# A change to a kernel

A Trainium2 kernel in raw Bass. Each change is traced through the code before it is run; then its result is given, and at the end why.

## The inputs

From the reference program:

~~~python
kernel_name = 'mk_adj_resnorm_d2_adj_r2_c0c3eb'
_drawn_inputs = setup_inputs
def setup_inputs(seed: int=0):
    np.random.seed(seed)
    _w = jnp.asarray
    def _rec_inputs():
        import jax
        import jax.numpy as jnp
        _gk = jax.random.key(seed)
        x = -8.776e-05 + 1 * jax.random.normal(jax.random.fold_in(_gk, 1), (4096, 128), jnp.float32)
        _a = jax.random.bernoulli(jax.random.fold_in(_gk, 2), 0.000976562, (4096, 4096))
        _a = jnp.logical_or(_a, jnp.eye(4096, dtype=bool))
        _af = _a.astype(jnp.float32)
        _af = _af * jax.random.uniform(jax.random.fold_in(_gk, 3), (4096, 4096), jnp.float32, 0.05, 1)
        adj = _af
        return (x, adj)
    x, adj = _rec_inputs()
    def _L0_gnn_setup():
        import jax, jax.numpy as jnp
        import numpy as np
        N = 10000
        D = 128
        F = 128
        K = F // 8
        key = jax.random.key(seed)
        k1, k2, k3, k4, k5 = jax.random.split(key, 5)
        h = jax.random.normal(k1, (N, D), dtype=jnp.float32)
        adj = jax.random.uniform(k2, (N, N), dtype=jnp.float32)
        W1 = jax.random.normal(k3, (D, K), dtype=jnp.float32) * 0.05
        W2 = jax.random.normal(k4, (K, D, F), dtype=jnp.float32) * 0.05
        b = jax.random.normal(k5, (K, F), dtype=jnp.float32) * 0.05
        return {'h': h, 'adj': adj, 'W1': W1, 'W2': W2, 'b': b}
    _L0_gnn_all = _L0_gnn_setup()
    _L0_gnn_in = {k: v for k, v in _L0_gnn_all.items() if k in ('W1', 'W2', 'b')}
    del _L0_gnn_all
    def _L1_gnn_setup():
        import jax, jax.numpy as jnp
        import numpy as np
        N = 4096
        D = 128
        CUTOFF = 1.0
        MU = 1.0
        SIGMA = 0.5
        def sensitivity(r, mu, sigma):
            return jnp.exp(-(1.0 / r - 1.0 / mu) ** 2 / (2.0 * sigma * sigma))
        key = jax.random.key(seed)
        k_z, k_d, k_w = jax.random.split(key, 3)
        z = jax.random.normal(k_z, (N, D), dtype=jnp.float32)
        dist_matrix = jax.random.uniform(k_d, (N, N), dtype=jnp.float32) * 2.0 + 0.05
        W = jax.random.normal(k_w, (D, D), dtype=jnp.float32)
        B = jnp.zeros((D,), dtype=jnp.float32)
        return {'z': z, 'dist_matrix': dist_matrix, 'W': W, 'B': B}
    _L1_gnn_all = _L1_gnn_setup()
    _L1_gnn_in = {k: v for k, v in _L1_gnn_all.items() if k in ('W', 'B')}
    del _L1_gnn_all
    return {'x': x, 'adj': adj, 'L0_gnn_W1': _L0_gnn_in['W1'], 'L0_gnn_W2': _L0_gnn_in['W2'], 'L0_gnn_b': _L0_gnn_in['b'], 'L1_gnn_W': _L1_gnn_in['W'], 'L1_gnn_B': _L1_gnn_in['B']}
def setup_inputs(seed=0):
    import zlib
    import numpy as np
    out = dict(_drawn_inputs(seed))
    spreads = {'L1_gnn_B': (0.0, 0.592)}
    factors = {}
    for name, (base, spread) in spreads.items():
        noise = np.random.default_rng([zlib.crc32(name.encode()), seed]).standard_normal(out[name].shape)
        drawn = base * np.exp(spread * noise) if base else spread * noise
        out[name] = jnp.asarray(drawn.astype(out[name].dtype))
    for name, factor in factors.items():
        out[name] = (out[name] * factor).astype(out[name].dtype)
    return out
~~~

## The kernel

This version passes the check below.

~~~python
from contextlib import ExitStack
import concourse.bass as bass
from concourse import mybir
F32 = mybir.dt.float32
F32R = mybir.dt.float32r
ALU = mybir.AluOpType
ACT = mybir.ActivationFunctionType
P = 128
CH = 4
BW = CH * P
EPS = 1e-5
TINY = 2.0 ** -60
SCALE_STEP = 0
ACT_ROUNDS = (0, 2, 4, 6)
VECTOR_SPLITS = (0, 1, 2, 3, 4, 5, 6, 7)
RING = 4
LAG = 3
LEAD = 1
SPLIT_LEAD = 3
ROW_LEAD = 5
COL_LEAD = 3
L1_BANKS = 4
EARLY = 5
TAIL_LAG = 2
MEAN_LAG = 1
SQUARE_LAG = 2
SCALE_LAG = 3
def at_least(engine, semaphore, count):
    if not isinstance(count, int) or count > 0:
        engine.wait_ge(semaphore, count)
def block_of(tensor, index):
    return tensor[:, bass.ds(index * BW, BW)]
def gnn_kernel(nc, adjT, xT, W1, W1T, W2, b0, W, B, outT):
    NB = adjT.shape[0]
    K = W1.shape[1]
    D = xT.shape[0]
    N = NB * BW
    KG = CH
    QUARTERS = K // KG
    HALF = CH // 2
    GROUPS = HALF * QUARTERS
    STEPS = HALF * (K + 1)
    FOLDS = HALF * (K.bit_length() - 1)
    assert D == P and xT.shape[1] == N and NB % RING == 0 and NB % 2 == 0
    with ExitStack() as ctx:
        def sb(name, shape, dt=F32, stack=ctx):
            return stack.enter_context(nc.sbuf_tensor(name, shape, dt))
        def psum(name, shape, stack=ctx):
            return stack.enter_context(nc.psum_tensor(name, shape, F32))
        def sem(name):
            return ctx.enter_context(nc.semaphore(name))
        x0_hi = sb("x0_hi", [P, NB * CH, P], F32R)
        x0_lo = sb("x0_lo", [P, NB * CH, P], F32R)
        sumT = sb("sumT", [P, N])
        row_in = sb("row_in", [P, RING, CH, BW])
        col_in = sb("col_in", [P, RING, CH, BW])
        wts = sb("wts", [P, RING, CH, BW])
        x_row = sb("x_row", [P, BW])
        W_sb = sb("W_sb", [P, P])
        W1_sb = sb("W1_sb", [P, K])
        W1T_sb = sb("W1T_sb", [K, P])
        b0_sb = sb("b0_sb", [K, P])
        W1b = sb("W1b", [P, P])
        B_sb = sb("B_sb", [P, CH, P])
        mean_w = sb("mean_w", [P, P])
        node = sb("node", [P, 2, CH, K])
        with ExitStack() as first:
            W2_hi = sb("W2_hi", [P, K, P], F32R, first)
            W2_lo = sb("W2_lo", [P, K, P], F32R, first)
            x_in = sb("x_in", [P, 2, BW], F32, first)
            x_hi = sb("x_hi", [P, 2, BW], F32R, first)
            x_lo = sb("x_lo", [P, 2, BW], F32R, first)
            x0_acc = sb("x0_acc", [P, 2, CH, P], F32, first)
            part_acc = sb("part_acc", [P, HALF, 2, P], F32, first)
            prods = sb("prods", [P, HALF, K, P], F32, first)
        adj_hi = sb("adj_hi", [P, 2, CH, BW], F32R)
        adj_lo = sb("adj_lo", [P, 2, CH, BW], F32R)
        y = sb("y", [P, BW])
        yc = sb("yc", [P, BW])
        sq = sb("sq", [P, BW])
        rstd = sb("rstd", [P, BW])
        x1T = sb("x1T", [P, BW])
        msg = sb("msg", [P, CH, P])
        W2_in = wts[:, 0, :, :].rearrange("p c (k f) -> p (c k) f", f=P)
        sq_f = [row_in[:, s, 0, :] for s in range(2)]
        rstd_f = [row_in[:, s, 1, :] for s in range(2)]
        acc_ps = psum("acc_ps", [P, BW])
        mean_ps = psum("mean_ps", [P, BW])
        node_ps = [acc_ps[:, 0:CH * K], mean_ps[:, 0:CH * K]]
        with ExitStack() as first:
            hw_ps = psum("hw_ps", [P, 2, 2, KG, P], first)
        l1_ps = psum("l1_ps", [P, L1_BANKS, BW])
        var_ps = psum("var_ps", [P, BW])
        msg_ps = psum("msg_ps", [P, CH, P])
        mean_f = [mean_ps[:, :], msg_ps[:, :, :].rearrange("p c f -> p (c f)")]
        var_f = [var_ps[:, :], acc_ps[:, :]]
        const_in = sem("const_in")
        w1_in = sem("w1_in")
        w2_in = sem("w2_in")
        x_in_sem = [sem(f"x_in_{s}") for s in range(2)]
        x_row_in = sem("x_row_in")
        row_tile_in = [sem(f"row_tile_in_{s}") for s in range(RING)]
        col_tile_in = [sem(f"col_tile_in_{s}") for s in range(RING)]
        mean_w_filled = sem("mean_w_filled")
        sum_cleared = sem("sum_cleared")
        w1b_made = sem("w1b_made")
        w1b_copied = sem("w1b_copied")
        w2_hi_made = sem("w2_hi_made")
        w2_lo_made = sem("w2_lo_made")
        x_hi_made = sem("x_hi_made")
        x_lo_made = sem("x_lo_made")
        node_made = sem("node_made")
        node_copied = sem("node_copied")
        hw_made = [sem(f"hw_made_{h}") for h in range(2)]
        prods_made = sem("prods_made")
        fold_step = sem("fold_step")
        sum_step = sem("sum_step")
        x0_hi_made = sem("x0_hi_made")
        x0_lo_made = sem("x0_lo_made")
        adj_hi_made = [sem(f"adj_hi_made_{s}") for s in range(2)]
        adj_lo_made = [sem(f"adj_lo_made_{s}") for s in range(2)]
        row_tile_done = sem("row_tile_done")
        acc_done = sem("acc_done")
        y_made = sem("y_made")
        mean_made = sem("mean_made")
        yc_made = sem("yc_made")
        sq_made = sem("sq_made")
        var_made = sem("var_made")
        ln_var_made = sem("ln_var_made")
        rstd_made = sem("rstd_made")
        x1_made = sem("x1_made")
        x1_added = sem("x1_added")
        msg_made = sem("msg_made")
        msg_copied = sem("msg_copied")
        ln_made = sem("ln_made")
        inv_made = sem("inv_made")
        square_made = sem("square_made")
        exp_made = sem("exp_made")
        wts_made = sem("wts_made")
        col_tile_done = sem("col_tile_done")
        sum_added = sem("sum_added")
        out_made = sem("out_made")
        out_stored = sem("out_stored")
        CONSTS = 4 * 16
        def row_tile_count(r, g):
            return 16 * (NB // RING * r + g // RING + 1)
        def numbered(c, u):
            return NB * c + u, u % RING, u % NB, c + u // NB
        def exists(r, g):
            return not isinstance(r, int) or 0 <= NB * r + g < NB * NB
        def is_early(c, u):
            return isinstance(c, int) and NB * c + u < RING
        def tail_tiles(g):
            if g == LAG - 2:
                return list(range(g - LAG, g - TAIL_LAG + 1))
            return [g - (LAG if g < LAG - 2 else TAIL_LAG)]
        def dve_steps(n):
            return KG * (n + 1) + (n + 1) // QUARTERS
        def lo_count(r, g):
            return NB // 2 * r + g // 2 + 1
        block = ctx.enter_context(nc.Block())
        @block.sync
        def _(sp):
            def load_row_tile(r, g):
                at_least(sp, adj_lo_made[g % 2], lo_count(r, g - RING))
                sp.dma_start(row_in[:, g % RING, :, :], adjT[r + g // NB, g % NB]).then_inc(row_tile_in[g % RING], 16)
            def load_col_tile(c, u):
                t, slot, j, col = numbered(c, u)
                at_least(sp, wts_made, t - RING + 1)
                sp.dma_start(col_in[:, slot, :, :], adjT[j, col]).then_inc(col_tile_in[slot], 16)
            def load_x_row(r):
                at_least(sp, y_made, r)
                sp.dma_start(x_row[:, :], block_of(xT, r)).then_inc(x_row_in, 16)
            def load_x(pair, s):
                g = pair * 2 + s
                at_least(sp, x_lo_made, g - 1)
                at_least(sp, node_made, g - 1)
                sp.dma_start(x_in[:, s, :], block_of(xT, g)).then_inc(x_in_sem[s], 16)
            sp.dma_start(W2_in, W2.rearrange("k c f -> c k f")).then_inc(w2_in, 16)
            load_x(0, 0)
            sp.dma_start(W1_sb[:, :], W1).then_inc(w1_in, 16)
            load_x(0, 1)
            sp.dma_start(W1T_sb[:, :], W1T).then_inc(const_in, 16)
            sp.dma_start(b0_sb[:, :], b0).then_inc(const_in, 16)
            sp.dma_start(W_sb[:, :], W).then_inc(const_in, 16)
            sp.dma_start(B_sb[:, :, :], B).then_inc(const_in, 16)
            load_x_row(0)
            for s in range(2):
                load_x(1, s)
            for g in range(RING):
                load_row_tile(0, g)
                load_col_tile(0, g)
            with sp.Fori(2, NB // 2) as pair:
                for s in range(2):
                    load_x(pair, s)
            for g in range(RING, ROW_LEAD):
                load_row_tile(0, g)
            def loads(r):
                if not isinstance(r, int) or 0 < r < NB:
                    load_x_row(r)
                for g in range(NB):
                    if exists(r, g + ROW_LEAD):
                        load_row_tile(r, g + ROW_LEAD)
                    if exists(r - 1, g + COL_LEAD) and not is_early(r - 1, g + COL_LEAD):
                        load_col_tile(r - 1, g + COL_LEAD)
            for r in (0, 1):
                loads(r)
            with sp.Fori(2, NB - 1) as r:
                loads(r)
            for r in (NB - 1, NB):
                loads(r)
            for j in range(NB):
                sp.wait_ge(out_made, j + 1)
                sp.dma_start(block_of(outT, j), block_of(sumT, j)).then_inc(out_stored, 16)
            sp.wait_ge(out_stored, 16 * NB)
        @block.tensor
        def _(pe):
            def node_product(pair, s):
                g = pair * 2 + s
                pe.wait_ge(x_in_sem[s], 16 * (pair + 1))
                at_least(pe, node_copied, g - 1)
                for c in range(CH):
                    mm = pe.matmul(node_ps[s][:, c * K:(c + 1) * K], x_in[:, s, c * P:(c + 1) * P], W1_sb[:, :],
                                   start=True, stop=True)
                mm.then_inc(node_made, 1)
            def hidden(pair, s):
                g = pair * 2 + s
                pe.wait_ge(x_lo_made, g + 1)
                for n in range(GROUPS):
                    for half in range(2):
                        c = HALF * half + n // QUARTERS
                        q = n % QUARTERS
                        if half == 0:
                            at_least(pe, sum_step, (g - int(n < 2)) * STEPS + dve_steps((n - 2) % GROUPS))
                        else:
                            at_least(pe, prods_made, g * GROUPS + n - 1)
                        out = hw_ps[:, half, n % 2, :, :]
                        nodes = slice(c * P, (c + 1) * P)
                        ks = slice(q * KG, (q + 1) * KG)
                        pe.matmul(out, x_hi[:, s, nodes], W2_hi[:, ks, :], start=True, stop=False)
                        pe.matmul(out, x_hi[:, s, nodes], W2_lo[:, ks, :], start=False, stop=False)
                        pe.matmul(out, x_lo[:, s, nodes], W2_hi[:, ks, :], start=False,
                                  stop=True).then_inc(hw_made[half], 1)
            def first_stage(pair, s):
                if not isinstance(pair, int) or pair * 2 + s + 1 < NB:
                    node_product(pair + s, 1 - s)
                hidden(pair, s)
            def row_tile(r, g):
                if g == 0:
                    at_least(pe, y_made, r)
                if isinstance(r, int) and r == 0:
                    pe.wait_ge(x0_lo_made, g + 1)
                pe.wait_ge(adj_lo_made[g % 2], lo_count(r, g))
                for c in range(CH):
                    k, s = g * CH + c, g % 2
                    pe.matmul(acc_ps[:, :], x0_hi[:, k, :], adj_hi[:, s, c, :], start=(g == 0 and c == 0), stop=False)
                    pe.matmul(acc_ps[:, :], x0_lo[:, k, :], adj_hi[:, s, c, :], start=False, stop=False)
                    mm = pe.matmul(acc_ps[:, :], x0_hi[:, k, :], adj_lo[:, s, c, :], start=False, stop=False)
                mm.then_inc(row_tile_done, 1)
            def node_bias(r):
                pe.wait_ge(x_row_in, 16 * (r + 1))
                if isinstance(r, int) and r == 0:
                    pe.wait_ge(w1b_copied, 1)
                pe.matmul(acc_ps[:, :], W1b[:, :], x_row[:, :], start=False, stop=True).then_inc(acc_done, 1)
            def mean(r):
                pe.wait_ge(y_made, r + 1)
                pe.matmul(mean_ps[:, :], mean_w[:, :], y[:, :], start=True, stop=True).then_inc(mean_made, 1)
            def variance(r):
                pe.wait_ge(sq_made, r + 1)
                pe.matmul(var_ps[:, :], mean_w[:, :], sq[:, :], start=True, stop=True).then_inc(var_made, 1)
            def messages(r):
                pe.wait_ge(x1_made, r + 1)
                for c in range(CH):
                    mm = pe.matmul(msg_ps[:, c, :], x1T[:, c * P:(c + 1) * P], W_sb[:, :], start=True, stop=True)
                mm.then_inc(msg_made, 1)
            def col_tile(c, u):
                t, slot, j, col = numbered(c, u)
                if j == 0:
                    pe.wait_ge(msg_copied, col + 1)
                at_least(pe, sum_added, t - L1_BANKS + 1)
                pe.wait_ge(wts_made, t + 1)
                for k in range(CH):
                    mm = pe.matmul(l1_ps[:, j % L1_BANKS, :], msg[:, k, :], wts[:, slot, k, :],
                                   start=(k == 0), stop=(k == CH - 1))
                mm.then_inc(col_tile_done, 1)
            def row(r):
                before = not isinstance(r, int) or r > 0
                for g in range(NB):
                    if before and g == LAG - 1:
                        messages(r - 1)
                    row_tile(r, g)
                    if g == NB - 1:
                        node_bias(r)
                    if exists(r - 1, g - LAG):
                        col_tile(r - 1, g - LAG)
                    if before and g == 0:
                        variance(r - 1)
                    if g == NB - 1:
                        mean(r)
            def tail(g):
                if g == LAG - 1:
                    messages(NB - 1)
                for u in tail_tiles(g):
                    if u < NB:
                        col_tile(NB - 1, u)
                if g == 0:
                    variance(NB - 1)
                i = g - TAIL_LAG - MEAN_LAG
                if 0 <= i < NB:
                    pe.wait_ge(sum_added, NB * (NB - 1) + i + 1)
                    pe.matmul(mean_f[i % 2], mean_w[:, :], block_of(sumT, i),
                              start=True, stop=True).then_inc(mean_made, 1)
                i = g - TAIL_LAG - SCALE_LAG
                if 0 <= i < NB:
                    pe.wait_ge(sq_made, NB + i + 1)
                    pe.matmul(var_f[i % 2], mean_w[:, :], sq_f[i % 2],
                              start=True, stop=True).then_inc(var_made, 1)
            pe.wait_ge(w1_in, 16)
            node_product(0, 0)
            pe.wait_ge(const_in, CONSTS)
            pe.matmul(var_ps[:, 0:P], W1T_sb[:, :], b0_sb[:, :], start=True, stop=True).then_inc(w1b_made, 1)
            pe.wait_ge(w2_lo_made, 1)
            for s in range(2):
                first_stage(0, s)
            with pe.Fori(1, NB // 2 - 1) as pair:
                for s in range(2):
                    first_stage(pair, s)
            for s in range(2):
                first_stage(NB // 2 - 1, s)
            pe.wait_ge(mean_w_filled, 1)
            for r in (0, 1):
                row(r)
            with pe.Fori(2, NB - 1) as r:
                row(r)
            row(NB - 1)
            for g in range(NB + TAIL_LAG + SCALE_LAG):
                tail(g)
        @block.scalar
        def _(act):
            def copy_node(g, s):
                act.wait_ge(node_made, g + 1)
                at_least(act, sum_step, (g - 1) * STEPS)
                at_least(act, prods_made, (g - 1) * GROUPS)
                act.activation(node[:, s, :, :], node_ps[s].rearrange("p (c k) -> p c k", k=K),
                               ACT.Copy).then_inc(node_copied, 1)
            def first_stage(pair, s):
                g = pair * 2 + s
                if not isinstance(pair, int) or g + 1 < NB:
                    copy_node(g + 1, 1 - s)
                act.wait_ge(node_copied, g + 1)
                for n in range(GROUPS):
                    c2, q = n // QUARTERS, n % QUARTERS
                    act.wait_ge(hw_made[1], g * GROUPS + n + 1)
                    if q == 0:
                        at_least(act, fold_step, (g - 1) * FOLDS + (c2 + 1) * FOLDS // HALF)
                    for kk in range(KG):
                        k = q * KG + kk
                        op = act.activation(prods[:, c2, k, :], hw_ps[:, 1, n % 2, kk, :], ACT.Copy,
                                            scale=node[:, s, HALF + c2, k:k + 1])
                    op.then_inc(prods_made, 1)
            def take_ln(c, u):
                t, slot, _, _ = numbered(c, u)
                act.wait_ge(col_tile_in[slot], 16 * (NB // RING * c + u // RING + 1))
                at_least(act, col_tile_done, t - RING + 1)
                act.activation(wts[:, slot, :, :], col_in[:, slot, :, :], ACT.Ln, bias=TINY).then_inc(ln_made, 1)
            def take_inverse(c, u):
                t, slot, _, _ = numbered(c, u)
                act.wait_ge(ln_made, t + 1)
                act.activation(wts[:, slot, :, :], wts[:, slot, :, :], ACT.Exp, scale=-1.0).then_inc(inv_made, 1)
            def take_exp(c, u):
                t, slot, _, _ = numbered(c, u)
                act.wait_ge(square_made, t + 1)
                act.activation(wts[:, slot, :, :], wts[:, slot, :, :], ACT.Exp, bias=-2.0,
                               scale=-2.0).then_inc(exp_made, 1)
            def round_adj(r, g):
                act.wait_ge(row_tile_in[g % RING], row_tile_count(r, g))
                at_least(act, row_tile_done, NB * r + g - 1)
                act.activation(adj_hi[:, g % 2, :, :], row_in[:, g % RING, :, :],
                               ACT.Copy).then_inc(adj_hi_made[g % 2], 1)
            def square(n, into, centred):
                act.wait_ge(yc_made, n + 1)
                act.activation(into, centred, ACT.Square).then_inc(sq_made, 1)
            def inverse_root(n, into, variance):
                act.wait_ge(var_made, n + 1)
                act.activation(into, variance, ACT.Ln, bias=EPS).then_inc(ln_var_made, 1)
                act.wait_ge(ln_var_made, n + 1)
                act.activation(into, into, ACT.Exp, scale=-0.5).then_inc(rstd_made, 1)
            act.preload_act_table_set("natural_log_exp_and_others")
            copy_node(0, 0)
            for s in range(2):
                first_stage(0, s)
            with act.Fori(1, NB // 2 - 1) as pair:
                for s in range(2):
                    first_stage(pair, s)
            for s in range(2):
                first_stage(NB // 2 - 1, s)
            for half in range(2):
                act.wait_ge(hw_made[half], NB * GROUPS)
            for g in range(SPLIT_LEAD):
                if g in ACT_ROUNDS:
                    round_adj(0, g)
            def row(r):
                before = not isinstance(r, int) or r > 0
                for g in range(NB):
                    c, u = (r - 1, g + LEAD) if before else (0, g + LEAD - EARLY)
                    starts = exists(c, u) and not (before and is_early(c, u))
                    if starts:
                        take_ln(c, u)
                    if before and g == 0:
                        inverse_root(r - 1, rstd[:, :], var_ps[:, :])
                    if starts:
                        take_inverse(c, u)
                    if g == NB - 1:
                        square(r, sq[:, :], yc[:, :])
                    if exists(c, u - 1) and not (before and is_early(c, u)):
                        take_exp(c, u - 1)
                    if exists(r, g + SPLIT_LEAD) and (g + SPLIT_LEAD) % NB in ACT_ROUNDS:
                        round_adj(r, g + SPLIT_LEAD)
            def tail(g):
                u = g + LEAD
                if u < NB:
                    take_ln(NB - 1, u)
                if g == 0:
                    inverse_root(NB - 1, rstd[:, :], var_ps[:, :])
                if u < NB:
                    take_inverse(NB - 1, u)
                if u - 1 < NB:
                    take_exp(NB - 1, u - 1)
                i = g - TAIL_LAG - SCALE_LAG
                if 0 <= i < NB:
                    inverse_root(NB + i, rstd_f[i % 2], var_f[i % 2])
            for r in (0, 1):
                row(r)
            with act.Fori(2, NB - 1) as r:
                row(r)
            row(NB - 1)
            for g in range(NB + TAIL_LAG + SCALE_LAG):
                tail(g)
        @block.vector
        def _(dve):
            def round_x(pair, s):
                g = pair * 2 + s
                dve.wait_ge(x_in_sem[s], 16 * (pair + 1))
                for half in range(2):
                    at_least(dve, hw_made[half], (g - 1) * GROUPS)
                dve.tensor_copy(x_hi[:, s, :], x_in[:, s, :]).then_inc(x_hi_made, 1)
                dve.wait_ge(x_hi_made, g + 1)
                dve.tensor_tensor(x_lo[:, s, :], x_in[:, s, :], x_hi[:, s, :], ALU.subtract).then_inc(x_lo_made, 1)
            def sum_over_k(g, s):
                dve.wait_ge(node_copied, g + 1)
                at_least(dve, x0_lo_made, g - 1)
                for n in range(GROUPS):
                    c, q = n // QUARTERS, n % QUARTERS
                    dve.wait_ge(hw_made[0], g * GROUPS + n + 1)
                    for kk in range(KG):
                        k = q * KG + kk
                        acc = part_acc[:, c, k % 2, :]
                        hw = hw_ps[:, 0, n % 2, kk, :]
                        scale = node[:, s, c, k:k + 1]
                        step = g * STEPS + c * (K + 1) + k
                        if k < 2:
                            dve.tensor_scalar(acc, hw, scale, None, ALU.mult).then_inc(sum_step, 1)
                        else:
                            dve.wait_ge(sum_step, step - 1)
                            dve.scalar_tensor_tensor(out=acc, in0=hw, scalar=scale, in1=acc, op0=ALU.mult,
                                                     op1=ALU.add).then_inc(sum_step, 1)
                    if q == QUARTERS - 1:
                        dve.wait_ge(sum_step, g * STEPS + c * (K + 1) + K)
                        dve.tensor_tensor(x0_acc[:, s, c, :], part_acc[:, c, 0, :], part_acc[:, c, 1, :],
                                          ALU.add).then_inc(sum_step, 1)
            def round_x0(g, s):
                dve.wait_ge(sum_step, (g + 1) * STEPS)
                dve.wait_ge(fold_step, (g + 1) * FOLDS)
                dve.tensor_copy(x0_hi[:, bass.ds(g * CH, CH), :], x0_acc[:, s, :, :]).then_inc(x0_hi_made, 1)
                dve.wait_ge(x0_hi_made, g + 1)
                dve.tensor_tensor(x0_lo[:, bass.ds(g * CH, CH), :], x0_acc[:, s, :, :],
                                  x0_hi[:, bass.ds(g * CH, CH), :], ALU.subtract).then_inc(x0_lo_made, 1)
            def first_stage(pair, s):
                g = pair * 2 + s
                if not isinstance(pair, int) or g + 1 < NB:
                    round_x(pair + s, 1 - s)
                sum_over_k(g, s)
                if not isinstance(pair, int) or g > 0:
                    round_x0(g - 1, 1 - s)
            def mask(c, u):
                t, slot, _, _ = numbered(c, u)
                dve.wait_ge(exp_made, t + 1)
                dve.scalar_tensor_tensor(out=wts[:, slot, :, :].rearrange("p c n -> p (c n)"),
                                         in0=col_in[:, slot, :, :].rearrange("p c n -> p (c n)"), scalar=1.0,
                                         in1=wts[:, slot, :, :].rearrange("p c n -> p (c n)"), op0=ALU.is_lt,
                                         op1=ALU.mult).then_inc(wts_made, 1)
            def take_square(c, u):
                t, slot, _, _ = numbered(c, u)
                dve.wait_ge(inv_made, t + 1)
                w = wts[:, slot, :, :].rearrange("p c n -> p (c n)")
                dve.scalar_tensor_tensor(out=w, in0=w, scalar=2.0, in1=w, op0=ALU.subtract,
                                         op1=ALU.mult).then_inc(square_made, 1)
            def round_adj(r, g):
                dve.wait_ge(row_tile_in[g % RING], row_tile_count(r, g))
                at_least(dve, row_tile_done, NB * r + g - 1)
                dve.tensor_copy(adj_hi[:, g % 2, :, :], row_in[:, g % RING, :, :]).then_inc(adj_hi_made[g % 2], 1)
            def split_adj(r, g):
                dve.wait_ge(adj_hi_made[g % 2], lo_count(r, g))
                dve.tensor_tensor(adj_lo[:, g % 2, :, :], row_in[:, g % RING, :, :], adj_hi[:, g % 2, :, :],
                                  ALU.subtract).then_inc(adj_lo_made[g % 2], 1)
            def residual(r):
                dve.wait_ge(acc_done, r + 1)
                dve.scalar_tensor_tensor(out=y[:, :], in0=acc_ps[:, :], scalar=0.0, in1=x_row[:, :], op0=ALU.max,
                                         op1=ALU.add).then_inc(y_made, 1)
            def centre(r):
                dve.wait_ge(mean_made, r + 1)
                dve.tensor_tensor(yc[:, :], y[:, :], mean_ps[:, :], ALU.subtract).then_inc(yc_made, 1)
            def scale_row(r):
                dve.wait_ge(rstd_made, r + 1)
                dve.tensor_tensor(x1T[:, :], yc[:, :], rstd[:, :], ALU.mult).then_inc(x1_made, 1)
                dve.wait_ge(x1_made, r + 1)
                if isinstance(r, int) and r == 0:
                    dve.wait_ge(sum_cleared, 1)
                at_least(dve, sum_added, r * NB + SCALE_STEP - LAG + 1)
                dve.tensor_tensor(block_of(sumT, r), block_of(sumT, r), x1T[:, :], ALU.add).then_inc(x1_added, 1)
            def copy_messages(r):
                dve.wait_ge(msg_made, r + 1)
                dve.tensor_tensor(msg[:, :, :], msg_ps[:, :, :], B_sb[:, :, :], ALU.add).then_inc(msg_copied, 1)
            def add_part(c, u):
                t, _, j, col = numbered(c, u)
                dve.wait_ge(col_tile_done, t + 1)
                if isinstance(c, int) and c == 0 and u == 0:
                    dve.wait_ge(sum_cleared, 1)
                at_least(dve, x1_added, c + int(u + LAG > SCALE_STEP))
                at_least(dve, sum_added, col * NB)
                dve.tensor_tensor(block_of(sumT, j), l1_ps[:, j % L1_BANKS, :], block_of(sumT, j),
                                  ALU.add).then_inc(sum_added, 1)
            dve.wait_ge(w2_in, 16)
            dve.tensor_copy(W2_hi[:, :, :], W2_in).then_inc(w2_hi_made, 1)
            round_x(0, 0)
            dve.wait_ge(w2_hi_made, 1)
            dve.tensor_tensor(W2_lo[:, :, :], W2_in, W2_hi[:, :, :], ALU.subtract).then_inc(w2_lo_made, 1)
            dve.wait_ge(w1b_made, 1)
            dve.tensor_copy(W1b[:, :], var_ps[:, 0:P]).then_inc(w1b_copied, 1)
            for s in range(2):
                first_stage(0, s)
            with dve.Fori(1, NB // 2 - 1) as pair:
                for s in range(2):
                    first_stage(pair, s)
            for s in range(2):
                first_stage(NB // 2 - 1, s)
            for half in range(2):
                dve.wait_ge(hw_made[half], NB * GROUPS)
            split_adj(0, 0)
            round_adj(0, 1)
            round_x0(NB - 1, 1)
            dve.wait_ge(x0_lo_made, NB)
            split_adj(0, 1)
            def row(r):
                before = not isinstance(r, int) or r > 0
                for g in range(NB):
                    c, u = (r - 1, g + LEAD) if before else (0, g + LEAD - EARLY)
                    if not before and g + 2 < NB and g + 2 in VECTOR_SPLITS:
                        split_adj(r, g + 2)
                    if exists(r - 1, g - LAG):
                        add_part(r - 1, g - LAG)
                    if before and g == LAG - 1:
                        copy_messages(r - 1)
                    if exists(c, u - 2) and not (before and is_early(c, u)):
                        mask(c, u - 2)
                    if g == NB - 1:
                        centre(r)
                    if exists(r, g + SPLIT_LEAD) and (g + SPLIT_LEAD) % NB not in ACT_ROUNDS:
                        round_adj(r, g + SPLIT_LEAD)
                    if g == NB - 2:
                        residual(r)
                    if before and g == SCALE_STEP:
                        scale_row(r - 1)
                    if exists(c, u) and not (before and is_early(c, u)):
                        take_square(c, u)
            def tail(g):
                def add_parts():
                    for u in tail_tiles(g):
                        if u < NB:
                            add_part(NB - 1, u)
                u = g + LEAD
                if u - 2 < NB:
                    mask(NB - 1, u - 2)
                i = g - TAIL_LAG - SQUARE_LAG
                if 0 <= i < NB:
                    dve.wait_ge(mean_made, NB + i + 1)
                    dve.tensor_tensor(block_of(sumT, i), block_of(sumT, i), mean_f[i % 2],
                                      ALU.subtract).then_inc(yc_made, 1)
                if g < TAIL_LAG:
                    add_parts()
                if g == SCALE_STEP:
                    scale_row(NB - 1)
                if g == TAIL_LAG - 1:
                    copy_messages(NB - 1)
                if u < NB:
                    take_square(NB - 1, u)
                if g >= TAIL_LAG:
                    add_parts()
                i = g - TAIL_LAG - SCALE_LAG
                if 0 <= i < NB:
                    dve.wait_ge(rstd_made, NB + i + 1)
                    dve.tensor_tensor(block_of(sumT, i), block_of(sumT, i), rstd_f[i % 2],
                                      ALU.mult).then_inc(out_made, 1)
            for r in (0, 1):
                row(r)
            with dve.Fori(2, NB - 1) as r:
                row(r)
            row(NB - 1)
            for g in range(NB + TAIL_LAG + SCALE_LAG):
                tail(g)
        @block.gpsimd
        def _(pool):
            def fold(g, s):
                at_least(pool, x0_lo_made, g - 1)
                step = g * FOLDS
                for c2 in range(HALF):
                    pool.wait_ge(prods_made, g * GROUPS + (c2 + 1) * QUARTERS)
                    left = K // 2
                    while left:
                        out = x0_acc[:, s, HALF + c2:HALF + c2 + 1, :] if left == 1 else prods[:, c2, 0:left, :]
                        if left < K // 2:
                            pool.wait_ge(fold_step, step)
                        pool.tensor_tensor(out, prods[:, c2, 0:left, :], prods[:, c2, left:2 * left, :],
                                           ALU.add).then_inc(fold_step, 1)
                        step = step + 1
                        left //= 2
            def first_stage(pair, s):
                g = pair * 2 + s
                fold(g, s)
            def split_adj(r, g):
                s = g % 2
                pool.wait_ge(adj_hi_made[s], lo_count(r, g))
                pool.tensor_tensor(adj_lo[:, s, :, :], row_in[:, g % RING, :, :], adj_hi[:, s, :, :],
                                   ALU.subtract).then_inc(adj_lo_made[s], 1)
            pool.memset(mean_w[:, :], 1.0 / D).then_inc(mean_w_filled, 1)
            pool.memset(sumT[:, :], 0.0).then_inc(sum_cleared, 1)
            for s in range(2):
                first_stage(0, s)
            with pool.Fori(1, NB // 2 - 1) as pair:
                for s in range(2):
                    first_stage(pair, s)
            for s in range(2):
                first_stage(NB // 2 - 1, s)
            for g in range(NB):
                if g not in VECTOR_SPLITS:
                    split_adj(0, g)
            with pool.Fori(1, NB) as r:
                for g in range(NB):
                    split_adj(r, g)
            for i in range(NB):
                pool.wait_ge(yc_made, NB + i + 1)
                pool.tensor_tensor(sq_f[i % 2], block_of(sumT, i), block_of(sumT, i), ALU.mult).then_inc(sq_made, 1)
def kernel(x, adj, L0_gnn_W1, L0_gnn_W2, L0_gnn_b, L1_gnn_W, L1_gnn_B):
    import numpy as np
    import concourse.bacc as bacc
    from concourse.bass_utils import run_bass_kernel_spmd
    x, adj, W1, W2, b0, W, B = (np.asarray(a) for a in (x, adj, L0_gnn_W1, L0_gnn_W2, L0_gnn_b, L1_gnn_W, L1_gnn_B))
    n, d = x.shape
    blocks = n // BW
    adjT = adj.reshape(blocks, BW, blocks, CH, P).transpose(0, 2, 4, 3, 1)
    arrays = {
        "adjT": adjT, "xT": x.T, "W1": W1, "W1T": W1.T, "W2": W2, "b0": b0, "W": W,
        "B": np.broadcast_to(B, (P, CH, d)),
    }
    arrays = {f"{name}_dram": np.ascontiguousarray(a) for name, a in arrays.items()}
    nc = bacc.Bacc("TRN2", target_bir_lowering=False, num_devices=1)
    args = [nc.dram_tensor(name, a.shape, mybir.dt.from_np(a.dtype), kind="ExternalInput").ap()
            for name, a in arrays.items()]
    outT = nc.dram_tensor("outT_dram", (d, n), F32, kind="ExternalOutput").ap()
    gnn_kernel(nc, *args, outT)
    result = run_bass_kernel_spmd(nc, [arrays], core_ids=[0])
    return np.ascontiguousarray(result.results[0]["outT_dram"].T)
~~~

## The check

Each version is built for the chip and then run in the instruction-level simulator with its race detector on. The run must end, and the outputs must be finite and agree with the reference within bounds. A version can fail by a data race, a semaphore race, a deadlock, NaN or inf, wrong values, a read of memory that it has not written, or a refusal by the build. The simulator fills memory that was never written with NaN and refuses most reads of bytes that still belong to an earlier tile. The race detector takes semaphore waits and drains, with what follows from them, as order. Queue order serves between TensorE's matmuls and transposes, except in the row-tile case below; on another engine it does not order a compute instruction's write after an earlier compute instruction's read, whatever the distance. It also counts as data races, when nothing orders them, two engines on one PSUM bank and 32-partition quadrant, reads included; two matmuls from different row tiles of one tiling mode into one bank and quadrant; and two Pool instructions in which different Q7 cores both read or both write the same 16 partitions, the cores being counted from each operand's start partition. A wait on an engine's compute instruction covers its earlier compute instructions. Most reads of SBUF or PSUM bytes last written under another tensor's name are refused, padding included.

## Change 1, to the kernel above

~~~diff
--- before.py
+++ after.py
@@ -21,6 +21,7 @@
 COL_LEAD = 3
 L1_BANKS = 4
 EARLY = 5
+HW_BANKS = (4, 2)
 TAIL_LAG = 2
 MEAN_LAG = 1
 SQUARE_LAG = 2
@@ -41,7 +42,7 @@
     GROUPS = HALF * QUARTERS
     STEPS = HALF * (K + 1)
     FOLDS = HALF * (K.bit_length() - 1)
-    assert D == P and xT.shape[1] == N and NB % RING == 0 and NB % 2 == 0
+    assert GROUPS % HW_BANKS[0] == 0 and GROUPS % HW_BANKS[1] == 0 and D == P and xT.shape[1] == N and NB % RING == 0 and NB % 2 == 0
     with ExitStack() as ctx:
         def sb(name, shape, dt=F32, stack=ctx):
             return stack.enter_context(nc.sbuf_tensor(name, shape, dt))
@@ -87,8 +88,9 @@
         acc_ps = psum("acc_ps", [P, BW])
         mean_ps = psum("mean_ps", [P, BW])
         node_ps = [acc_ps[:, 0:CH * K], mean_ps[:, 0:CH * K]]
+        w1b_ps = mean_ps[:, CH * K:CH * K + P]
         with ExitStack() as first:
-            hw_ps = psum("hw_ps", [P, 2, 2, KG, P], first)
+            hw_ps = [psum(f"hw_ps_{half}", [P, banks, KG, P], first) for half, banks in enumerate(HW_BANKS)]
         l1_ps = psum("l1_ps", [P, L1_BANKS, BW])
         var_ps = psum("var_ps", [P, BW])
         msg_ps = psum("msg_ps", [P, CH, P])
@@ -230,11 +232,12 @@
                     for half in range(2):
                         c = HALF * half + n // QUARTERS
                         q = n % QUARTERS
+                        banks = HW_BANKS[half]
                         if half == 0:
-                            at_least(pe, sum_step, (g - int(n < 2)) * STEPS + dve_steps((n - 2) % GROUPS))
+                            at_least(pe, sum_step, (g - int(n < banks)) * STEPS + dve_steps((n - banks) % GROUPS))
                         else:
-                            at_least(pe, prods_made, g * GROUPS + n - 1)
-                        out = hw_ps[:, half, n % 2, :, :]
+                            at_least(pe, prods_made, g * GROUPS + n + 1 - banks)
+                        out = hw_ps[half][:, n % banks, :, :]
                         nodes = slice(c * P, (c + 1) * P)
                         ks = slice(q * KG, (q + 1) * KG)
                         pe.matmul(out, x_hi[:, s, nodes], W2_hi[:, ks, :], start=True, stop=False)
@@ -318,7 +321,7 @@
             pe.wait_ge(w1_in, 16)
             node_product(0, 0)
             pe.wait_ge(const_in, CONSTS)
-            pe.matmul(var_ps[:, 0:P], W1T_sb[:, :], b0_sb[:, :], start=True, stop=True).then_inc(w1b_made, 1)
+            pe.matmul(w1b_ps, W1T_sb[:, :], b0_sb[:, :], start=True, stop=True).then_inc(w1b_made, 1)
             pe.wait_ge(w2_lo_made, 1)
             for s in range(2):
                 first_stage(0, s)
@@ -355,7 +358,7 @@
                         at_least(act, fold_step, (g - 1) * FOLDS + (c2 + 1) * FOLDS // HALF)
                     for kk in range(KG):
                         k = q * KG + kk
-                        op = act.activation(prods[:, c2, k, :], hw_ps[:, 1, n % 2, kk, :], ACT.Copy,
+                        op = act.activation(prods[:, c2, k, :], hw_ps[1][:, n % HW_BANKS[1], kk, :], ACT.Copy,
                                             scale=node[:, s, HALF + c2, k:k + 1])
                     op.then_inc(prods_made, 1)
             def take_ln(c, u):
@@ -455,7 +458,7 @@
                     for kk in range(KG):
                         k = q * KG + kk
                         acc = part_acc[:, c, k % 2, :]
-                        hw = hw_ps[:, 0, n % 2, kk, :]
+                        hw = hw_ps[0][:, n % HW_BANKS[0], kk, :]
                         scale = node[:, s, c, k:k + 1]
                         step = g * STEPS + c * (K + 1) + k
                         if k < 2:
@@ -536,7 +539,7 @@
             dve.wait_ge(w2_hi_made, 1)
             dve.tensor_tensor(W2_lo[:, :, :], W2_in, W2_hi[:, :, :], ALU.subtract).then_inc(w2_lo_made, 1)
             dve.wait_ge(w1b_made, 1)
-            dve.tensor_copy(W1b[:, :], var_ps[:, 0:P]).then_inc(w1b_copied, 1)
+            dve.tensor_copy(W1b[:, :], w1b_ps).then_inc(w1b_copied, 1)
             for s in range(2):
                 first_stage(0, s)
             with dve.Fori(1, NB // 2 - 1) as pair:
~~~

### Trace

1. The diff, hunk by hunk.
- `HW_BANKS = (4, 2)`: a new constant.
- The assert gains `GROUPS % HW_BANKS[0] == 0` and the same for `HW_BANKS[1]`.
- PSUM: a new view `w1b_ps = mean_ps[:, CH*K : CH*K+P]`; `hw_ps` becomes two tensors, `hw_ps_0` [P,4,KG,P] and `hw_ps_1` [P,2,KG,P], in the `first` stack.
- PE `hidden`: waits on `sum_step` and `prods_made` are rewritten with `banks`; the output is `hw_ps[half][:, n % banks]`.
- PE prologue: the W1b matmul writes `w1b_ps` (in `mean_ps`) instead of `var_ps[:, 0:P]`.
- ACT reads `hw_ps[1][:, n % 2, kk, :]`.
- DVE `sum_over_k` reads `hw_ps[0][:, n % 4, kk, :]`.
- DVE prologue copies W1b from `w1b_ps`.

2. Constants. K=16, NB=8, KG=4, QUARTERS=4, HALF=2, GROUPS=8, STEPS=34, FOLDS=8. The assert holds: 8%4 = 8%2 = 0. `w1b_ps` is columns 64..191 of a 512-column tensor, in bounds. `node_ps[1]` is columns 0..63 of the same tensor.

3. PSUM space. One slot [KG,P] is 512 fp32 = 2 KiB = one bank. `acc_ps` and `mean_ps` take a bank each, `hw_ps_0` four and `hw_ps_1` two: 8 banks, 16384 bytes of 16384 per partition. After `first` closes, `l1_ps` (4), `var_ps` (1) and `msg_ps` (1) reuse those six. In allocation order `l1_ps` lies over `hw_ps_0`, and `var_ps` and `msg_ps` over `hw_ps_1`. The allocator is not printed; the total fits exactly.

4. PE wait for half 0. `dve_steps(n) = 4(n+1) + (n+1)//4` gives 4, 8, 12, 17, 21, 25, 29, 34.
- g=0, n=0..3: −34+21 = −13, −9, −5, 0, all skipped; banks 0..3 are fresh.
- g=0, n=4: wait ≥ dve_steps(0) = 4, the four DVE reads of group 0 in bank 0. At n=7: ≥17, which includes group 3's reads.
- g=3, n=0: 2·34+21 = 89, the end of group 4 of block 2, which used bank 0.
- g=7, n=3: 6·34+34 = 238, group 7 of block 6 in bank 3. At n=7: 7·34+17 = 255.
Each wait names the last reader of the bank that is overwritten. Inside `Fori`, g ≥ 2, so the counts are positive. DVE's read follows `dve.wait_ge(hw_made[0], g * GROUPS + n + 1)` and uses the same `n % 4`. The waits are looser than before, so they add no cycle.

5. Half 1. With banks=2, `g*GROUPS + n + 1 - 2` equals the old `g*GROUPS + n - 1`, and ACT's index is still `n % 2`. At g=0, n=2 the wait is ≥1, ACT's group 0 in slot 0. That count is correct.

6. Reuse of the six banks by the second stage. `var_ps` is first written by `variance(0)` in row 1. PE has by then passed `pe.wait_ge(x0_lo_made, g + 1)` up to 8. That count follows `round_x0(7)`, which waits on `sum_step ≥ 272` and `fold_step ≥ 64`, and the folds wait on `prods_made ≥ 64`. All reads of both `hw_ps` tensors precede it. `l1_ps` and `msg_ps` are first written in row 1 too, each with `start=True` before any read, so this closes.

7. Values in the `mean_ps` bank. The W1b matmul has `start=True, stop=True` and writes [128,128] under the name `mean_ps`; DVE reads it after `dve.wait_ge(w1b_made, 1)`. `node_product` matmuls into columns 0..63 use `start=True`. The Trainium skill, PSUM — Partial Sum Buffer, states that such a matmul clears the written-bits of the bank but not its data, so the W1b bytes survive. The operand is legal for both engines.

8. Who else touches that bank early? PE order: `node_product(0,0)` into `acc_ps`, the W1b matmul, `pe.wait_ge(w2_lo_made, 1)`, then `first_stage(0,0)`, which starts with `node_product(0 + 0, 1)`. There g=1, s=1. Its waits are `pe.wait_ge(x_in_sem[1], 16)` and `at_least(pe, node_copied, 0)`, the latter skipped. It then issues four matmuls into `node_ps[1]` = `mean_ps[:, 0:64]`, on all 128 partitions.

9. DVE order: the W2_hi copy, `round_x(0, 0)`, the subtract that increments `w2_lo_made`, `dve.wait_ge(w1b_made, 1)`, then `dve.tensor_copy(W1b[:, :], w1b_ps)`, which increments `w1b_copied`. The copy reads the `mean_ps` bank on all four quadrants.

10. Is DVE's copy ordered with PE's `node_product(0,1)`?
- Copy before matmul: PE's only DVE wait at that point is `w2_lo_made ≥ 1`, incremented by the instruction before the copy, so it does not cover the copy. `w1b_copied` is waited on only in `node_bias(0)`, far later. `x_in_sem[1]` comes from `load_x(0, 1)`, whose waits (`x_lo_made ≥ 0`, `node_made ≥ 0`) are skipped.
- Matmul before copy: `w1b_made` rides on the W1b matmul, which precedes `node_product(0,1)`, so it does not cover those four matmuls.
The columns are disjoint (64..191 against 0..63), but the same skill page states that two engines on one bank and quadrant collide even on disjoint columns. The check counts this as a data race. Both engines are released by the same `w2_lo_made` event. Neither order exists on any schedule. In the old code the copy read `var_ps`, a bank outside the four of `hw_ps`, which no other engine touched then.

11. A second pair on that bank. ACT's `first_stage(0,0)` runs `copy_node(1, 1)`, which reads `node_ps[1]` after `act.wait_ge(node_made, 2)`; its `sum_step` and `prods_made` waits are 0 and skipped. Through PE it inherits only `w2_lo_made`, so this ACT read is unordered with DVE's W1b copy as well. Read against read on one bank and quadrant also counts.

12. Later trips. `node_product` for g=3 comes after `hidden(0,1)`, which waits on `x_lo_made ≥ 2`, incremented by DVE after the copy, so later writes to the bank are ordered. The `mean(0)` write follows `y_made ≥ 1`. The fault is confined to the prologue.

13. Weighing. Space fits to the byte, the ring counts are right, and no wait becomes unsatisfiable. The fault that is certain on every schedule is the unordered use of the `mean_ps` bank by DVE's W1b copy and PE's `node_product(0,1)`, with ACT's `copy_node(1,1)` just behind it. A build refusal over the full PSUM is possible but the sums do not support it. The forecast is a data race by PSUM bank conflict in the prologue.

Verdict before the run: it fails with a data race (chance of passing: 5 in 100).

### Result

The version failed with a data race.

~~~text
PsumBankConflict: PSUM bank conflict (core 0): PE WRITE(mean_ps) and the earlier DVE READ(mean_ps) both use PSUM bank 1, partitions 0-31, and nothing orders them: the earlier instruction is DVE instruction #5 and engine PE is only synchronized with DVE instructions through #4.
Prior Instruction I-2360 : DVE TensorCopy wait:S[w1b_made]>=1 out=[dt.float32@W1b_set:[[128, 128], [1, 128]]] in=[dt.float32@mean_ps_set+64:[[512, 128], [1, 128]]]  update:S[w1b_copied]++1
Current Instruction I-360 :  PE Matmult wait:S[x_in_1]>=16 out=[dt.float32@mean_ps_set:[[512, 128], [1, 16]]] in=[dt.float32@W1_sb_set:[[16, 128], [1, 16]], dt.float32@x_in_set+512:[[1024, 128], [1, 128]]] start_tensor_calc=True stop_tensor_calc=True tile_size=(128, 128) tile_position=(0, 0) 
~~~

## Trying a fix

Step 10 found this fault. In the message, DVE instruction #5 is the W1b copy, which reads `mean_ps` at offset 64; PE knows DVE only through #4. PE's `I-360`, released by `x_in_1`, writes bank 1. PE needs a wait on `w1b_copied` first.

~~~diff
--- before.py
+++ after.py
@@ -324,4 +324,5 @@
             pe.matmul(w1b_ps, W1T_sb[:, :], b0_sb[:, :], start=True, stop=True).then_inc(w1b_made, 1)
             pe.wait_ge(w2_lo_made, 1)
+            pe.wait_ge(w1b_copied, 1)
             for s in range(2):
                 first_stage(0, s)
~~~

PE now issues `node_product(0, 1)` only after the W1b copy. ACT's `copy_node(1, 1)` waits on `node_made >= 2` and inherits that order, which closes step 11 too. No cycle arises: the copy needs `w1b_made`, from an earlier PE matmul. The remaining risk is a hidden fault in the ring of four or the reused banks; `part_acc` stays ordered, since the wait for 21 steps covers the add at step 17. Chance of passing: 92 in 100.

The patched version passed the check.

The run confirms that one wait on `w1b_copied` lets the version pass; the patched version was not run on a chip. This cures the fault, since PE now follows the completed copy. It gives up the overlap of `node_product(0, 1)` with that copy and keeps the whole change. Moving DVE's W1b copy ahead of the W2_lo subtract would be another place to mend, not run.

## Why change 1 failed

The deciding rule is the check's: two engines on one PSUM bank and quadrant need an order, whatever the columns. In the original kernel the copy read `var_ps`, whose bank no other engine used at that time.

The Trainium skill, PSUM — Partial Sum Buffer, states that such an overlap raises `PSUM_COLLISION` and can give the reader wrong data, so on a chip the run could end with that error and a wrong `W1b` when the two overlap (not run).

The trace in hindsight. Step 10 decided it, on the sequences of steps 8 and 9. One sentence of step 10 is false: `w2_lo_made` does not release both engines. DVE increments it and only PE waits on it, while DVE's copy waits on `w1b_made`. The step's conclusion stands.

Step 3 rested on the unprinted allocator for the placement of `l1_ps`, `var_ps` and `msg_ps`; the order in step 6 holds whichever of the six banks each of them takes. The runs settle that the eight banks fit and that `mean_ps` is bank 1. The patched version keeps the ring waits of steps 4 and 5 unchanged, so the check accepts them. The second pair, in step 11, is not in the message, which names the first of the four matmuls that ACT's read waits for; the patched version orders it through `w1b_copied` and `node_made`.

To carry over. When a PSUM result is moved into spare columns of a bank that another view already uses, list every engine's access to that bank that is not already ordered before the moved write or after its last read. Each pair of accesses by two engines to one quadrant of the bank needs an order that covers the access itself, directly or through other waits; a wait on the instruction before it does not give that order.
